# A change to a kernel

A Trainium2 kernel in Tile for eight cores. Each change is traced through the code before it is run; then its result is given, and at the end why.

## The inputs

From the reference program:

~~~python
kernel_name = 'mk_adaln_ffn_d1_seqx_r4_4a0a41'
~~~

The reference program's inputs, by name, type and shape, before any split over the cores:

~~~text
x: bfloat16 [2, 1024, 256]
cond_1024: bfloat16 [2, 256]
L0_cond_Wx: bfloat16 [256, 256]
L0_cond_Wh: bfloat16 [256, 256]
L0_cond_b: bfloat16 [256]
L0_ffn_gate_w: bfloat16 [8, 256]
L0_ffn_wg: bfloat16 [8, 1024, 256]
L0_ffn_wu: bfloat16 [8, 1024, 256]
L0_ffn_wd: bfloat16 [8, 256, 1024]
~~~

## The kernel

This version passes the check below.

~~~python
import concourse.bass as bass
from concourse import mybir
from concourse.libnrt import (
    PhysicalAddress,
    get_dma_mask_from_physical,
    logical_to_physical_core_id,
)
from concourse.masks import make_identity
BF = mybir.dt.bfloat16
FH = mybir.dt.float16
F32 = mybir.dt.float32
ACT = mybir.ActivationFunctionType
OP = mybir.AluOpType
AX = mybir.AxisListType
L = 4
NG = 6
WARM = L * (NG - 1)
HALO = 32
TT = 128
XC = HALO + TT
CAP = 96
BIG = 256
NARM = 128
def input_shard_spec():
    return {}
def _peer(arm, rank):
    base = arm.logical - arm.logical % 8
    phys = logical_to_physical_core_id(base + rank, arm.node_id_4, trn_type="TRN2")
    legal = get_dma_mask_from_physical(int(arm) % 128, phys)
    return PhysicalAddress.from_phys(phys, node_id=arm.node_id_4), legal
def _pick(legal, first, n):
    out, k = 0, 0
    engines = [e for e in range(16) if legal >> e & 1]
    for i in range(n):
        out |= 1 << engines[(first + i) % len(engines)]
    return out
def _die_exchange(tc, cc, sem, done, dst, src):
    for arm in tc.SwitchCoreId([mybir.EngineType.Pool], n=NARM):
        me = arm.logical % 8
        die = me & 4
        tr = []
        for j in range(4):
            pa, legal = _peer(arm, die + j)
            mask = 0xF << (4 * j)
            assert mask & legal == mask
            tr.append(
                bass.RemoteDMATransfer(
                    dma_engine_mask=mask,
                    srcs=[bass.Src(src(j))],
                    dsts=[bass.Dst(dst(me & 3), rid=pa.rid, pnc=pa.pnc, write_sem=sem.sem)],
                )
            )
        cc.remote_dma_fused(tr, local_sem=done)
ROWS = {
    0: [(0, 0, 96, 0)],
    1: [(0, 96, 32, 0), (1, 0, 64, 32)],
    2: [(1, 64, 64, 0), (2, 0, 32, 64)],
    3: [(2, 32, 96, 0)],
}
def _return_rows(tc, cc, sem, done, dst, src, to):
    share = 16 // len(to)
    for arm in tc.SwitchCoreId([mybir.EngineType.Pool], n=NARM):
        me = arm.logical % 8
        die = me & 4
        tr = []
        for n, j in enumerate(to):
            pa, legal = _peer(arm, die + j)
            first = n * share
            for m, (t, p0, rows, q0) in enumerate(ROWS[j]):
                cnt = share if len(ROWS[j]) == 1 else share * (1 if rows == 32 else 3) // 4
                mask = ((1 << cnt) - 1) << first
                first += cnt
                assert mask & legal == mask
                tr.append(
                    bass.RemoteDMATransfer(
                        dma_engine_mask=mask,
                        srcs=[bass.Src(src(t, p0, rows))],
                        dsts=[bass.Dst(dst(me & 3, q0, rows), rid=pa.rid, pnc=pa.pnc, write_sem=sem.sem)],
                    )
                )
        cc.remote_dma_fused(tr, local_sem=done)
def kernel(tc, ins, outs):
    nc = tc.nc
    E = mybir.EngineType
    with (
        tc.sbuf_pool(name="sb", bufs=1) as sb,
        tc.sbuf_pool(name="wk", bufs=3) as wk,
        tc.psum_pool(name="pa", bufs=4) as pa,
        tc.psum_pool(name="pb", bufs=4) as pb,
        tc.manual_schedule(engines={E.PE, E.Activation, E.DVE, E.SP}),
    ):
        _body(tc, nc, ins, outs[0], sb, wk, pa, pb)
def _body(tc, nc, ins, out, sb, wk, pa, pb):
    x, cond = ins["x"], ins["cond_1024"]
    Wx_d, Wh_d, b_d = ins["L0_cond_Wx"], ins["L0_cond_Wh"], ins["L0_cond_b"]
    gw_d, wg_d, wu_d, wd_d = (
        ins["L0_ffn_gate_w"],
        ins["L0_ffn_wg"],
        ins["L0_ffn_wu"],
        ins["L0_ffn_wd"],
    )
    recv = [sb.tile([128, 4, 2, CAP], FH, name=f"recv{e}") for e in range(2)]
    yrecv = [sb.tile([CAP, 4, 256], BF, name=f"yrecv{e}") for e in range(2)]
    obuf = [[sb.tile([128, 2, 256], BF, name=f"obuf{q}{b}") for b in range(2)] for q in range(4)]
    Wx = sb.tile([128, 2, 256], BF, name="Wx")
    nc.sync.dma_start(out=Wx[:], in_=Wx_d.rearrange("(k p) h -> p k h", p=128))
    Wh = sb.tile([128, 2, 256], BF, name="Wh")
    nc.sync.dma_start(out=Wh[:], in_=Wh_d.rearrange("(k p) h -> p k h", p=128))
    pid_a = nc.scalar.partition_id()
    xh = sb.tile([HALO, 2, 256], BF, name="xh")
    hoff = nc.scalar.snap(((pid_a + 7) & 7) * TT + (TT - HALO))
    nc.scalar.dma_start(
        out=xh[:], in_=x[:, bass.ds(hoff, HALO), :].rearrange("b p d -> p b d")
    )
    xm = sb.tile([128, 2, 256], BF, name="xm")
    nc.scalar.dma_start(
        out=xm[:], in_=x[:, bass.ds(pid_a * TT, TT), :].rearrange("b p d -> p b d")
    )
    dumb = sb.tile([128, 512], BF, name="dumb")
    nc.vector.memset(dumb[:], 0.0)
    warm = sb.tile([128, 1], F32, name="warm")
    nc.vector.memset(warm[:], 0.0)
    nc.scalar.activation(warm[:], warm[:], ACT.Silu)
    def warm_pe(n):
        dps = pa.tile([128, 512], F32, name="dps", tag="A")
        for i in range(n):
            nc.tensor.matmul(dps[:], lhsT=dumb[:, 0:128], rhs=dumb[:], start=True, stop=True)
    warm_pe(7)
    identb = sb.tile([128, 128], BF, name="identb")
    make_identity(nc, identb[:])
    brow = sb.tile([1, 256], BF, name="brow")
    nc.gpsimd.dma_start(out=brow[:], in_=b_d[None, :])
    small = sb.tile([2, 256], BF, name="small")
    nc.gpsimd.dma_start(out=small[:], in_=cond[:, :])
    gw = sb.tile([8, 256], BF, name="gw")
    nc.gpsimd.dma_start(out=gw[:], in_=gw_d[:, :])
    pid_s = nc.sync.partition_id()
    j_s = nc.sync.snap((pid_s & 3) * 2)
    wn = {}
    for e in range(2):
        for kind, d in ((0, wg_d), (1, wu_d)):
            t = sb.tile([128, 8, 256], BF, name=f"wn{kind}{e}")
            nc.sync.dma_start(
                out=t[:],
                in_=d[bass.ds(j_s + e, 1), :, :].rearrange("o (i p) h -> p (o i) h", p=128),
            )
            wn[kind, e] = t
        t = sb.tile([128, 2, 1024], BF, name=f"wn2{e}")
        nc.sync.dma_start(
            out=t[:],
            in_=wd_d[bass.ds(j_s + e, 1), :, :].rearrange("o (t p) i -> p (o t) i", p=128),
        )
        wn[2, e] = t
    cm = sb.tile([128, 2, 8], F32, name="cm")
    nc.vector.memset(cm[:], 0.0)
    nc.vector.memset(cm[:, 0, 1:8], 1.0)
    nc.vector.memset(cm[:, 1, 0:1], 1.0)
    ind = sb.tile([128, 2, XC], BF, name="ind")
    nc.vector.memset(ind[:], 0.0)
    nc.vector.memset(ind[0:1, :, :], 1.0)
    h0x = sb.tile([128, 2, 3], BF, name="h0x")
    nc.vector.memset(h0x[:], 0.0)
    aug = sb.tile([128, 256], BF, name="aug")
    nc.vector.memset(aug[:], 0.0)
    pid_v = nc.vector.partition_id()
    masks = sb.tile([128, 2], F32, name="masks")
    nc.vector.tensor_copy(masks[:], cm[:, :, bass.ds(pid_v, 1)].rearrange("p a b -> p (a b)"))
    nc.vector.tensor_scalar(
        ind[0:1, :, 0:HALO], ind[0:1, :, 0:HALO], masks[0:1, 0:1], None, op0=OP.mult
    )
    nc.vector.scalar_tensor_tensor(
        ind[0:3, :, HALO], identb[0:3, 1:3], masks[0:3, 1:2], ind[0:3, :, HALO],
        op0=OP.mult, op1=OP.add,
    )
    tri = sb.tile([128, 128], BF, name="tri")
    nc.gpsimd.memset(tri[:], 1.0)
    nc.gpsimd.affine_select(
        out=tri[:], in_=tri[:], pattern=[[1, 128]], compare_op=OP.is_gt, fill=0.0,
        base=0, channel_multiplier=-1,
    )
    nc.gpsimd.affine_select(
        out=tri[:], in_=tri[:], pattern=[[1, 128]], compare_op=OP.not_equal, fill=-float(BIG),
        base=0, channel_multiplier=-1,
    )
    ones = sb.tile([128, 128], BF, name="ones")
    nc.gpsimd.memset(ones[:], 1.0)
    iota_i = sb.tile([128, 4, CAP], mybir.dt.int32, name="iota_i")
    nc.gpsimd.iota(iota_i[:], pattern=[[0, 4], [1, CAP]], base=-BIG, channel_multiplier=0)
    iota1 = sb.tile([128, 4, CAP], BF, name="iota1")
    nc.gpsimd.tensor_copy(iota1[:], iota_i[:])
    for q in range(4):
        for b in range(2):
            nc.gpsimd.memset(obuf[q][b][:], 0.0)
    tp0 = pb.tile([128, 2, 2], BF, name="tp0", tag="B")
    for k in range(2):
        nc.tensor.transpose(tp0[:, k, :], small[0:2, k * 128 : (k + 1) * 128], identb[0:2, 0:2])
    nc.vector.tensor_copy(h0x[:, :, 1:3], tp0[:])
    xT = sb.tile([128, 2, 2, XC], BF, name="xT")
    tp = pb.tile([128, 2, 2, TT], BF, name="tpx", tag="B")
    for k in range(2):
        for b in range(2):
            nc.tensor.transpose(tp[:, k, b, :], xm[:, b, k * 128 : (k + 1) * 128], identb[:])
    nc.vector.tensor_copy(xT[:, :, :, HALO:XC], tp[:])
    tph = pb.tile([128, 2, 2, HALO], BF, name="tph", tag="B")
    for k in range(2):
        for b in range(2):
            nc.tensor.transpose(
                tph[:, k, b, :], xh[:, b, k * 128 : (k + 1) * 128], identb[0:HALO, 0:HALO]
            )
    nc.scalar.activation(xT[:, :, :, 0:HALO], tph[:], ACT.Copy, scale=masks[:, 0:1])
    aps = pb.tile([3, 256], F32, name="aps", tag="B")
    for k in range(2):
        nc.tensor.matmul(aps[:], lhsT=h0x[:, k, :], rhs=Wh[:, k, :], start=(k == 0), stop=False)
    nc.tensor.matmul(aps[:], lhsT=identb[0:1, 0:3], rhs=brow[:], start=False, stop=True)
    nc.scalar.copy(aug[0:3, :], aps[:])
    def prefill(g):
        ps = pa.tile([128, 2, 2 * TT], F32, name="ps", tag="A")
        w0 = HALO - WARM + L * g
        jobs = []
        for src_ in (0, 1, 2):
            for m in range(2):
                ms = slice(m * 128, (m + 1) * 128)
                o = ps[:, m, :].rearrange("p (b t) -> p b t", b=2)
                if src_ < 2:
                    lhsT, rhs = Wx[:, src_, ms], xT[:, src_, :, w0 : w0 + TT]
                else:
                    lhsT, rhs = aug[:, ms], ind[:, :, w0 : w0 + TT]
                def job(o=o, lhsT=lhsT, rhs=rhs, first=(src_ == 0 and m == 0)):
                    nc.tensor.matmul(o, lhsT=lhsT, rhs=rhs, start=first, stop=False, skip_group_check=True)
                jobs.append(job)
        return ps, jobs
    ps, jobs = prefill(0)
    for jb in jobs[:4]:
        jb()
    for jb in jobs[4:]:
        jb()
    gwT = sb.tile([128, 2, 8], BF, name="gwT")
    tpg = pb.tile([128, 2, 8], BF, name="tpg", tag="B")
    for k in range(2):
        nc.tensor.transpose(tpg[:, k, :], gw[:, k * 128 : (k + 1) * 128], identb[0:8, 0:8])
    nc.vector.tensor_copy(gwT[:], tpg[:])
    identh = sb.tile([128, 128], FH, name="identh")
    nc.vector.tensor_copy(identh[:], identb[:])
    wT = [sb.tile([128, 2, 2, 1024], BF, name=f"wT{kind}") for kind in range(3)]
    wdT = wT[2][:].rearrange("p e q (i h) -> p e (q i) h", h=256)
    def wprep():
        for e in range(2):
            for kind in range(3):
                for q in range(2):
                    tpw = pb.tile([128, 1024], BF, name="tpw", tag="B")
                    for n in range(8):
                        if kind < 2:
                            src_ = wn[kind, e][:, n, q * 128 : (q + 1) * 128]
                        else:
                            it = q * 4 + n // 2
                            src_ = wn[2, e][:, n % 2, it * 128 : (it + 1) * 128]
                        nc.tensor.transpose(tpw[:, n * 128 : (n + 1) * 128], src_, identb[:])
                        if n == 7:
                            nc.vector.tensor_copy(wT[kind][:, e, q, :], tpw[:])
                        yield
    wp = wprep()
    hT = sb.tile([128, 2, 2 * TT], FH, name="hT")
    hw = sb.tile([128, 2, 64], FH, name="hw")
    hs = None
    nxt = None
    for g in range(NG):
        for s in range(L):
            pv = ps[:].rearrange("p m (c s) -> p m c s", s=L)[:, :, :, s]
            if hs is not None:
                for m in range(2):
                    for k in range(2):
                        nc.tensor.matmul(
                            pv[:, m, :], lhsT=Wh[:, k, m * 128 : (m + 1) * 128],
                            rhs=hs[:, k, :], start=False, stop=(k == 1),
                            skip_group_check=True,
                        )
            if g == NG - 2 and s == L - 1:
                hs = hw[:]
            elif g < NG - 1:
                ht = wk.tile([128, 2, 64], FH, name="ht")
                hs = ht[:]
            else:
                hs = hT[:].rearrange("p m (c s) -> p m c s", s=L)[:, :, :, s]
            nc.scalar.activation(hs, pv, ACT.Tanh)
            if g + 1 < NG:
                if s == 0:
                    nxt, jobs = prefill(g + 1)
                for jb in jobs[2 * s : 2 * s + 2]:
                    jb()
            if g + s > 0:
                for _ in range(7 if s == L - 1 or g == NG - 1 else 3):
                    next(wp, None)
        ps = nxt
    for _ in wp:
        pass
    lg = pb.tile([128, 2, 8], F32, name="lg", tag="B")
    for b in range(2):
        for k in range(2):
            nc.tensor.matmul(
                lg[:, b, :], lhsT=hT[:, k, b * TT : (b + 1) * TT], rhs=gwT[:, k, :],
                start=(b == 0 and k == 0), stop=(k == 1), skip_group_check=True,
            )
    th = pb.tile([128, 2, 256], FH, name="th", tag="B")
    for b in range(2):
        for k in range(2):
            nc.tensor.transpose(
                th[:, b, k * 128 : (k + 1) * 128], hT[:, k, b * TT : (b + 1) * TT], identh[:]
            )
    m8 = sb.tile([128, 2, 8], F32, name="m8")
    for b in range(2):
        nc.vector.max(m8[:, b, :], lg[:, b, :])
    sel = sb.tile([128, 2, 8], BF, name="sel")
    nc.vector.tensor_tensor(
        sel[:], lg[:], m8[:, :, 1:2].to_broadcast([128, 2, 8]), op=OP.is_ge
    )
    cnt = pb.tile([128, 2, 8], F32, name="cnt", tag="B")
    nc.tensor.matmul(cnt[:, 0, :], lhsT=tri[:], rhs=sel[:, 0, :], start=True, stop=True, skip_group_check=True)
    nc.tensor.matmul(cnt[:, 1, :], lhsT=tri[:], rhs=sel[:, 1, :], start=False, stop=False, skip_group_check=True)
    nc.tensor.matmul(cnt[:, 1, :], lhsT=ones[:], rhs=sel[:, 0, :], start=False, stop=True, skip_group_check=True)
    warm_pe(1)
    htok = sb.tile([128, 2, 256], FH, name="htok")
    nc.scalar.copy(htok[:], th[:])
    warm_pe(2)
    P = [sb.tile([128, 2, 4, CAP], BF, name=f"P{par}") for par in range(2)]
    disp = [sb.tile([128, 4, 2, CAP], FH, name=f"disp{par}") for par in range(2)]
    def one_hot(par, b):
        nc.vector.tensor_tensor(
            P[par][:, b],
            iota1[:],
            cnt[:, b, :].rearrange("p (j e) -> p j e", e=2)[:, :, par : par + 1].to_broadcast([128, 4, CAP]),
            op=OP.is_equal,
        )
    def dispatch(par):
        dps_ = [pa.tile([128, 4, CAP], F32, name="dp", tag="A") for k in range(2)]
        for b in range(2):
            for k in range(2):
                nc.tensor.matmul(
                    dps_[k][:].rearrange("p e s -> p (e s)"),
                    lhsT=htok[:, b, k * 128 : (k + 1) * 128],
                    rhs=P[par][:, b].rearrange("p e s -> p (e s)"),
                    start=(b == 0), stop=(b == 1),
                )
        nc.scalar.copy(disp[par][:, :, 0, :], dps_[0][:])
        return lambda: nc.vector.tensor_copy(disp[par][:, :, 1, :], dps_[1][:])
    one_hot(0, 0)
    one_hot(0, 1)
    evac = dispatch(0)
    one_hot(1, 0)
    evac()
    one_hot(1, 1)
    dispatch(1)()
    is1 = sb.tile([128, 2, 8], F32, name="is1")
    nc.vector.tensor_tensor(
        is1[:], lg[:], m8[:, :, 0:1].to_broadcast([128, 2, 8]), op=OP.is_ge
    )
    dl = sb.tile([128, 2], F32, name="dl")
    nc.vector.tensor_sub(dl[:], m8[:, :, 0], m8[:, :, 1])
    th1 = sb.tile([128, 2], F32, name="th1")
    nc.scalar.activation(th1[:], dl[:], ACT.Tanh, scale=0.5)
    w2 = sb.tile([128, 2], F32, name="w2")
    nc.vector.tensor_scalar(w2[:], th1[:], -0.5, 0.5, op0=OP.mult, op1=OP.add)
    wt = sb.tile([128, 2, 8], F32, name="wt")
    wtb = sb.tile([128, 2, 8], BF, name="wtb")
    for b in range(2):
        nc.vector.tensor_scalar(wt[:, b, :], is1[:, b, :], th1[:, b : b + 1], None, op0=OP.mult)
        nc.vector.scalar_tensor_tensor(
            wtb[:, b, :], sel[:, b, :], w2[:, b : b + 1], wt[:, b, :], op0=OP.mult, op1=OP.add
        )
    Pw = [sb.tile([128, 2, 4, CAP], BF, name=f"Pw{par}") for par in range(2)]
    PT = [sb.tile([CAP, 4, 2, TT], BF, name=f"PT{par}") for par in range(2)]
    def combine_weights(par, b):
        nc.vector.tensor_tensor(
            Pw[par][:, b],
            P[par][:, b],
            wtb[:, b, :].rearrange("p (j e) -> p j e", e=2)[:, :, par : par + 1].to_broadcast([128, 4, CAP]),
            op=OP.mult,
        )
    def combine_matrix(par):
        tpp = pb.tile([CAP, 4, 2, TT], BF, name="tpp", tag="B")
        for j in range(4):
            for b in range(2):
                nc.tensor.transpose(tpp[:, j, b, :], Pw[par][:, b, j, :], identb[:])
        nc.scalar.copy(PT[par][:, 0:2], tpp[:, 0:2])
        nc.vector.tensor_copy(PT[par][:, 2:4], tpp[:, 2:4])
    groups = [list(range(8))]
    with tc.collective(
        replica_groups=groups,
        shared_outs=[t[:] for t in recv + yrecv + sum(obuf, [])],
        sems=13,
    ) as cc:
        s_d0, s_d1, s_y0, s_y1, s_done, *s_o = cc.sems
        for par, s_d in ((0, s_d0), (1, s_d1)):
            _die_exchange(
                tc, cc, s_d, s_done,
                lambda r, par=par: recv[par][:, r].rearrange("p k s -> p (k s)"),
                lambda j, par=par: disp[par][:, j].rearrange("p k s -> p (k s)"),
            )
        N = 4 * CAP
        hid = [sb.tile([128, 8, N], BF, name=f"hid{e}") for e in range(2)]
        def gate_up(e, it):
            G = pa.tile([128, N], F32, name="G", tag="A")
            U = pa.tile([128, N], F32, name="U", tag="A")
            for kind, ps_ in ((0, G), (1, U)):
                for k in range(2):
                    nc.tensor.matmul(
                        ps_[:], lhsT=wT[kind][:, e, k, it * 128 : (it + 1) * 128],
                        rhs=recv[e][:, :, k, :], start=(k == 0), stop=(k == 1),
                    )
            sg = wk.tile([128, N], BF, name="sg")
            nc.scalar.activation(sg[:], G[:], ACT.Silu)
            nc.vector.tensor_mul(hid[e][:, it, :], U[:], sg[:])
        def down(e, t):
            yp = pb.tile([128, 256], F32, name="yp", tag="B")
            for it in range(8):
                nc.tensor.matmul(
                    yp[:], lhsT=hid[e][:, it, t * 128 : (t + 1) * 128], rhs=wdT[:, e, it, :],
                    start=(it == 0), stop=(it == 7),
                )
            nc.scalar.copy(ysend[e][:, t, :], yp[:])
        def give_back(e, sem, to):
            _return_rows(
                tc, cc, sem, s_done,
                lambda r, q0, rows, e=e: yrecv[e][q0 : q0 + rows, r, :],
                lambda t, p0, rows, e=e: ysend[e][p0 : p0 + rows, t, :],
                to=to,
            )
        ysend = [sb.tile([128, 3, 256], BF, name=f"ysend{e}") for e in range(2)]
        cc.wait_inc(s_d0, 16, acquire=[recv[0][:]])
        for it in range(8):
            gate_up(0, it)
            if it in (1, 3, 4, 6):
                n = (1, 3, 4, 6).index(it)
                combine_weights(n // 2, n % 2)
        cc.wait_inc(s_d1, 16, acquire=[recv[1][:]])
        gate_up(1, 0)
        down(0, 0)
        combine_matrix(0)
        down(0, 1)
        for it in range(1, 8):
            gate_up(1, it)
        down(0, 2)
        give_back(0, s_y0, range(4))
        ops = [pb.tile([128, 256], F32, name="op_", tag="B") for b in range(2)]
        for b in range(2):
            nc.tensor.matmul(ops[b][:], lhsT=identb[:], rhs=xm[:, b, :], start=True, stop=False)
        down(1, 0)
        down(1, 1)
        give_back(1, s_y1, (0, 1))
        down(1, 2)
        give_back(1, s_y1, (2, 3))
        combine_matrix(1)
        cc.wait_inc(s_y0, 16, acquire=[yrecv[0][:]])
        for e in range(2):
            if e == 1:
                cc.wait_inc(s_y1, 32, acquire=[yrecv[1][:]])
            for b in range(2):
                for j in range(4):
                    nc.tensor.matmul(
                        ops[b][:], lhsT=PT[e][:, j, b, :], rhs=yrecv[e][:, j, :],
                        start=False, stop=(e == 1 and j == 3),
                    )
        osend = [sb.tile([128, 256], BF, name=f"osend{b}") for b in range(2)]
        nc.vector.tensor_copy(osend[0][:], ops[0][:])
        nc.scalar.copy(osend[1][:], ops[1][:])
        for b in range(2):
            for arm in tc.SwitchCoreId([mybir.EngineType.Pool], n=NARM):
                me = arm.logical % 8
                pa0, legal = _peer(arm, 0)
                q = me // 2
                tr = [
                    bass.RemoteDMATransfer(
                        dma_engine_mask=_pick(legal, 0, 8),
                        srcs=[bass.Src(osend[b][:])],
                        dsts=[bass.Dst(obuf[q][b][:, me % 2], rid=pa0.rid, pnc=pa0.pnc, write_sem=s_o[2 * q + b].sem)],
                    )
                ]
                cc.remote_dma_fused(tr, local_sem=s_done)
                if me == 0:
                    for q in (0, 2, 1, 3):
                        cc.wait_inc(s_o[2 * q + b], 16, acquire=[obuf[q][b][:]])
        cc.wait_inc(
            s_done, 5 * 16 + 2 * 8,
            acquire_for_writing=[t[:] for t in disp + ysend + osend],
            block_collective=True,
        )
    for q in (0, 2, 1, 3):
        for b in range(2):
            eng = nc.sync if b == 0 else nc.scalar
            eng.dma_start(
                out=out[b, q * 256 : (q + 1) * 256, :].rearrange("(r p) d -> p r d", p=128),
                in_=obuf[q][b][:],
            )
~~~

## The check

Each version is built for the chip and then run in the instruction-level simulator with its race detector on. The run must end, and the outputs must be finite and agree with the reference within bounds. A version can fail by a data race, a semaphore race, a deadlock, NaN or inf, wrong values, a read of memory that it has not written, or a refusal by the build. The simulator fills memory that was never written with NaN and refuses most reads of bytes that still belong to an earlier tile. Tile gives a tile its slot at its first write; tiles of one tag take their slots in the order in which the code first writes them, while other ready work may be reordered; a deadlock over slots is found when the kernel is built.

## Change 1, to the kernel above

~~~diff
--- before.py
+++ after.py
@@ -13,11 +13,13 @@
 OP = mybir.AluOpType
 AX = mybir.AxisListType
 L = 4
-NG = 6
-WARM = L * (NG - 1)
+WARM = 18
+STEPS = WARM + L
+NG = -(-STEPS // L)
 HALO = 32
 TT = 128
-XC = HALO + TT
+XC = HALO + TT + L
+MAX_DEFECT = 2.0 ** -8
 CAP = 96
 BIG = 256
 NARM = 128
@@ -79,6 +81,140 @@
                     )
                 )
         cc.remote_dma_fused(tr, local_sem=done)
+def _dense_expert(tc, nc, d, er, hTs, wcol, acc, wn, wT, hidd, pa, wk, identb):
+    for kind in range(2):
+        nc.sync.dma_start(
+            out=wn[kind][:], in_=d[kind][bass.ds(er, 1), :, :].rearrange("o (i p) h -> p (o i) h", p=128)
+        )
+    nc.sync.dma_start(
+        out=wn[2][:], in_=d[2][bass.ds(er, 1), :, :].rearrange("o (t p) i -> p (o t) i", p=128)
+    )
+    for kind in range(3):
+        for q in range(2):
+            tpw = pa.tile([128, 1024], BF, name="tpwd", tag="A")
+            for n in range(8):
+                if kind < 2:
+                    src_ = wn[kind][:, n, q * 128 : (q + 1) * 128]
+                else:
+                    it = q * 4 + n // 2
+                    src_ = wn[2][:, n % 2, it * 128 : (it + 1) * 128]
+                nc.tensor.transpose(tpw[:, n * 128 : (n + 1) * 128], src_, identb[:])
+            nc.vector.tensor_copy(wT[kind][:, 0, q, :], tpw[:])
+    wdT = wT[2][:, 0].rearrange("p q (i h) -> p (q i) h", h=256)
+    for it in range(8):
+        ps_ = []
+        for kind in range(2):
+            p_ = pa.tile([128, 256], F32, name="GU"[kind] + "d", tag="A")
+            for k in range(2):
+                nc.tensor.matmul(
+                    p_[:], lhsT=wT[kind][:, 0, k, it * 128 : (it + 1) * 128], rhs=hTs[:, k, :],
+                    start=(k == 0), stop=(k == 1),
+                )
+            ps_.append(p_)
+        sgd = wk.tile([128, 256], BF, name="sgd")
+        nc.scalar.activation(sgd[:], ps_[0][:], ACT.Silu)
+        nc.vector.tensor_mul(hidd[:, it, :], ps_[1][:], sgd[:])
+    for b in range(2):
+        yp = pa.tile([128, 256], F32, name="ypd", tag="A")
+        for it in range(8):
+            nc.tensor.matmul(
+                yp[:], lhsT=hidd[:, it, b * 128 : (b + 1) * 128], rhs=wdT[:, it, :],
+                start=(it == 0), stop=(it == 7),
+            )
+        nc.vector.scalar_tensor_tensor(
+            acc[:, b, :], yp[:], wcol(b), acc[:, b, :], op0=OP.mult, op1=OP.add
+        )
+def _exact(tc, nc, sb, pa, pb, wk, t, x, out, d, wn, wT, hidd):
+    Wx, Wh, brow, ones, gwT, h0x, identb, cm = t
+    Wh32 = sb.tile([128, 2, 256], F32, name="Wh32")
+    nc.vector.tensor_copy(Wh32[:], Wh[:])
+    hc = sb.tile([128, 2, 2], F32, name="hc")
+    nc.vector.tensor_copy(hc[:], h0x[:, :, 1:3])
+    io8 = sb.tile([128, 8], mybir.dt.int32, name="io8")
+    nc.gpsimd.iota(io8[:], pattern=[[1, 8]], base=0, channel_multiplier=0)
+    io8f = sb.tile([128, 8], F32, name="io8f")
+    nc.vector.tensor_copy(io8f[:], io8[:])
+    xb = sb.tile([128, 2, 256], BF, name="xb")
+    xTf = sb.tile([128, 2, 256], BF, name="xTf")
+    XW = sb.tile([128, 2, 2, 128], F32, name="XW")
+    hTf = sb.tile([128, 2, 2, 128], FH, name="hTf")
+    m8f = sb.tile([128, 2, 8], F32, name="m8f")
+    lsf = sb.tile([128, 2, 8], F32, name="lsf")
+    ix = sb.tile([128, 2, 8], mybir.dt.uint32, name="ix")
+    ixf = sb.tile([128, 2, 8], F32, name="ixf")
+    pr = sb.tile([128, 2, 3], F32, name="pr")
+    cw = sb.tile([128, 2, 8], F32, name="cw")
+    one2 = sb.tile([128, 2, 8], F32, name="one2")
+    acc = sb.tile([128, 2, 256], F32, name="acc2")
+    ob = sb.tile([128, 2, 256], BF, name="ob")
+    with tc.For_i(0, 8, 1) as i:
+        nc.sync.dma_start(
+            out=xb[:], in_=x[:, bass.ds(i * TT, TT), :].rearrange("b p d -> p b d")
+        )
+        tp = pb.tile([128, 2, 256], BF, name="tpf", tag="B")
+        for k in range(2):
+            for b in range(2):
+                nc.tensor.transpose(
+                    tp[:, k, b * TT : (b + 1) * TT], xb[:, b, k * 128 : (k + 1) * 128], identb[:]
+                )
+        nc.vector.tensor_copy(xTf[:], tp[:])
+        for m in range(2):
+            ms = slice(m * 128, (m + 1) * 128)
+            px = pa.tile([128, 256], F32, name="px", tag="A")
+            for k in range(2):
+                nc.tensor.matmul(px[:], lhsT=Wx[:, k, ms], rhs=xTf[:, k, :], start=(k == 0), stop=False)
+            for b in range(2):
+                nc.tensor.matmul(
+                    px[:, b * TT : (b + 1) * TT], lhsT=brow[:, ms], rhs=ones[0:1, :],
+                    start=False, stop=(b == 1), skip_group_check=True,
+                )
+            nc.vector.tensor_copy(XW[:, m].rearrange("p b t -> p (b t)"), px[:])
+        with tc.For_i(0, TT, 1) as tt:
+            pz = pa.tile([128, 2, 2], F32, name="pz", tag="A")
+            for m in range(2):
+                for k in range(2):
+                    nc.tensor.matmul(
+                        pz[:, m, :], lhsT=Wh32[:, k, m * 128 : (m + 1) * 128], rhs=hc[:, k, :],
+                        start=(m == 0 and k == 0), stop=(k == 1), skip_group_check=True,
+                    )
+            z = wk.tile([128, 2, 2], F32, name="z")
+            nc.vector.tensor_add(z[:, :, :, None], pz[:, :, :, None], XW[:, :, :, bass.ds(tt, 1)])
+            nc.scalar.activation(hc[:], z[:], ACT.Tanh)
+            nc.vector.tensor_copy(hTf[:, :, :, bass.ds(tt, 1)], hc[:, :, :, None])
+        lgf = pb.tile([128, 2, 8], F32, name="lgf", tag="B")
+        for b in range(2):
+            for k in range(2):
+                nc.tensor.matmul(
+                    lgf[:, b, :], lhsT=hTf[:, k, b, :], rhs=gwT[:, k, :],
+                    start=(b == 0 and k == 0), stop=(k == 1), skip_group_check=True,
+                )
+        nc.vector.tensor_copy(lsf[:], lgf[:])
+        for b in range(2):
+            nc.vector.max(m8f[:, b, :], lsf[:, b, :])
+            nc.vector.max_index(ix[:, b, :], m8f[:, b, :], lsf[:, b, :])
+        nc.vector.tensor_copy(ixf[:], ix[:])
+        nc.vector.tensor_sub(pr[:, :, 0], m8f[:, :, 0], m8f[:, :, 1])
+        nc.scalar.activation(pr[:, :, 0], pr[:, :, 0], ACT.Tanh, scale=0.5)
+        nc.vector.tensor_scalar(pr[:, :, 1], pr[:, :, 0], 0.5, 0.5, op0=OP.mult, op1=OP.add)
+        nc.vector.tensor_scalar(pr[:, :, 2], pr[:, :, 0], -0.5, 0.5, op0=OP.mult, op1=OP.add)
+        for b in range(2):
+            nc.vector.tensor_scalar(
+                one2[:, b, :], io8f[:], ixf[:, b, 1:2], pr[:, b, 2:3], op0=OP.is_equal, op1=OP.mult
+            )
+            nc.vector.tensor_scalar(
+                cw[:, b, :], io8f[:], ixf[:, b, 0:1], pr[:, b, 1:2], op0=OP.is_equal, op1=OP.mult
+            )
+        nc.vector.tensor_add(cw[:], cw[:], one2[:])
+        nc.vector.memset(acc[:], 0.0)
+        with tc.For_i(0, 8, 1) as e:
+            _dense_expert(
+                tc, nc, d, e, hTf[:].rearrange("p k b t -> p k (b t)"),
+                lambda b: cw[:, b, bass.ds(e, 1)], acc, wn, wT, hidd, pa, wk, identb,
+            )
+        nc.vector.tensor_add(ob[:], acc[:], xb[:])
+        nc.sync.dma_start(
+            out=out[:, bass.ds(i * TT, TT), :].rearrange("b p d -> p b d"), in_=ob[:]
+        )
 def kernel(tc, ins, outs):
     nc = tc.nc
     E = mybir.EngineType
@@ -102,6 +238,7 @@
     recv = [sb.tile([128, 4, 2, CAP], FH, name=f"recv{e}") for e in range(2)]
     yrecv = [sb.tile([CAP, 4, 256], BF, name=f"yrecv{e}") for e in range(2)]
     obuf = [[sb.tile([128, 2, 256], BF, name=f"obuf{q}{b}") for b in range(2)] for q in range(4)]
+    chkb = sb.tile([128, 8, 12], FH, name="chkb")
     Wx = sb.tile([128, 2, 256], BF, name="Wx")
     nc.sync.dma_start(out=Wx[:], in_=Wx_d.rearrange("(k p) h -> p k h", p=128))
     Wh = sb.tile([128, 2, 256], BF, name="Wh")
@@ -184,6 +321,7 @@
     )
     ones = sb.tile([128, 128], BF, name="ones")
     nc.gpsimd.memset(ones[:], 1.0)
+    nc.gpsimd.memset(chkb[:], 0.0)
     iota_i = sb.tile([128, 4, CAP], mybir.dt.int32, name="iota_i")
     nc.gpsimd.iota(iota_i[:], pattern=[[0, 4], [1, CAP]], base=-BIG, channel_multiplier=0)
     iota1 = sb.tile([128, 4, CAP], BF, name="iota1")
@@ -196,11 +334,12 @@
         nc.tensor.transpose(tp0[:, k, :], small[0:2, k * 128 : (k + 1) * 128], identb[0:2, 0:2])
     nc.vector.tensor_copy(h0x[:, :, 1:3], tp0[:])
     xT = sb.tile([128, 2, 2, XC], BF, name="xT")
+    nc.gpsimd.memset(xT[:, :, :, HALO + TT :], 0.0)
     tp = pb.tile([128, 2, 2, TT], BF, name="tpx", tag="B")
     for k in range(2):
         for b in range(2):
             nc.tensor.transpose(tp[:, k, b, :], xm[:, b, k * 128 : (k + 1) * 128], identb[:])
-    nc.vector.tensor_copy(xT[:, :, :, HALO:XC], tp[:])
+    nc.vector.tensor_copy(xT[:, :, :, HALO : HALO + TT], tp[:])
     tph = pb.tile([128, 2, 2, HALO], BF, name="tph", tag="B")
     for k in range(2):
         for b in range(2):
@@ -263,34 +402,35 @@
     hw = sb.tile([128, 2, 64], FH, name="hw")
     hs = None
     nxt = None
-    for g in range(NG):
-        for s in range(L):
-            pv = ps[:].rearrange("p m (c s) -> p m c s", s=L)[:, :, :, s]
-            if hs is not None:
-                for m in range(2):
-                    for k in range(2):
-                        nc.tensor.matmul(
-                            pv[:, m, :], lhsT=Wh[:, k, m * 128 : (m + 1) * 128],
-                            rhs=hs[:, k, :], start=False, stop=(k == 1),
-                            skip_group_check=True,
-                        )
-            if g == NG - 2 and s == L - 1:
-                hs = hw[:]
-            elif g < NG - 1:
-                ht = wk.tile([128, 2, 64], FH, name="ht")
-                hs = ht[:]
-            else:
-                hs = hT[:].rearrange("p m (c s) -> p m c s", s=L)[:, :, :, s]
-            nc.scalar.activation(hs, pv, ACT.Tanh)
-            if g + 1 < NG:
-                if s == 0:
-                    nxt, jobs = prefill(g + 1)
-                for jb in jobs[2 * s : 2 * s + 2]:
-                    jb()
-            if g + s > 0:
-                for _ in range(7 if s == L - 1 or g == NG - 1 else 3):
-                    next(wp, None)
-        ps = nxt
+    for n in range(STEPS):
+        g, s = divmod(n, L)
+        pv = ps[:].rearrange("p m (c s) -> p m c s", s=L)[:, :, :, s]
+        if hs is not None:
+            for m in range(2):
+                for k in range(2):
+                    nc.tensor.matmul(
+                        pv[:, m, :], lhsT=Wh[:, k, m * 128 : (m + 1) * 128],
+                        rhs=hs[:, k, :], start=False, stop=(k == 1),
+                        skip_group_check=True,
+                    )
+        if n == WARM - 1:
+            hs = hw[:]
+        elif n < WARM:
+            ht = wk.tile([128, 2, 64], FH, name="ht")
+            hs = ht[:]
+        else:
+            hs = hT[:].rearrange("p m (c s) -> p m c s", s=L)[:, :, :, n - WARM]
+        nc.scalar.activation(hs, pv, ACT.Tanh)
+        if g + 1 < NG:
+            if s == 0:
+                nxt, jobs = prefill(g + 1)
+            for jb in jobs[2 * s : 2 * s + 2]:
+                jb()
+        if n > 0:
+            for _ in range(7 if s == L - 1 else 4):
+                next(wp, None)
+        if s == L - 1:
+            ps = nxt
     for _ in wp:
         pass
     lg = pb.tile([128, 2, 8], F32, name="lg", tag="B")
@@ -342,6 +482,7 @@
                 )
         nc.scalar.copy(disp[par][:, :, 0, :], dps_[0][:])
         return lambda: nc.vector.tensor_copy(disp[par][:, :, 1, :], dps_[1][:])
+    tot = pb.tile([128, 8], F32, name="tot", tag="B")
     one_hot(0, 0)
     one_hot(0, 1)
     evac = dispatch(0)
@@ -349,6 +490,8 @@
     evac()
     one_hot(1, 1)
     dispatch(1)()
+    for b in range(2):
+        nc.tensor.matmul(tot[:], lhsT=ones[:], rhs=sel[:, b, :], start=(b == 0), stop=(b == 1))
     is1 = sb.tile([128, 2, 8], F32, name="is1")
     nc.vector.tensor_tensor(
         is1[:], lg[:], m8[:, :, 0:1].to_broadcast([128, 2, 8]), op=OP.is_ge
@@ -366,6 +509,15 @@
         nc.vector.scalar_tensor_tensor(
             wtb[:, b, :], sel[:, b, :], w2[:, b : b + 1], wt[:, b, :], op0=OP.mult, op1=OP.add
         )
+    wl = sb.tile([128, 2, 8], F32, name="wl")
+    nc.vector.scalar_tensor_tensor(
+        wl[:], cnt[:], float(CAP - BIG), wtb[:], op0=OP.is_ge, op1=OP.mult
+    )
+    over = sb.tile([1, 16], mybir.dt.int32, name="over")
+    nc.vector.tensor_scalar(over[:, 0:8], tot[0:1, :], float(CAP), None, op0=OP.is_gt)
+    tmax = sb.tile([1, 1], F32, name="tmax")
+    nc.vector.tensor_reduce(tmax[:], tot[0:1, :], axis=AX.X, op=OP.max)
+    nc.vector.tensor_scalar(over[:, 8:9], tmax[:], float(CAP), None, op0=OP.is_gt)
     Pw = [sb.tile([128, 2, 4, CAP], BF, name=f"Pw{par}") for par in range(2)]
     PT = [sb.tile([CAP, 4, 2, TT], BF, name=f"PT{par}") for par in range(2)]
     def combine_weights(par, b):
@@ -385,10 +537,10 @@
     groups = [list(range(8))]
     with tc.collective(
         replica_groups=groups,
-        shared_outs=[t[:] for t in recv + yrecv + sum(obuf, [])],
-        sems=13,
+        shared_outs=[t[:] for t in recv + yrecv + sum(obuf, []) + [chkb]],
+        sems=14,
     ) as cc:
-        s_d0, s_d1, s_y0, s_y1, s_done, *s_o = cc.sems
+        s_d0, s_d1, s_y0, s_y1, s_c, s_done, *s_o = cc.sems
         for par, s_d in ((0, s_d0), (1, s_d1)):
             _die_exchange(
                 tc, cc, s_d, s_done,
@@ -425,12 +577,67 @@
                 to=to,
             )
         ysend = [sb.tile([128, 3, 256], BF, name=f"ysend{e}") for e in range(2)]
+        dd = sb.tile([128, 2, 2, 31], F32, name="dd")
+        chk = sb.tile([128, 12], FH, name="chk")
+        hwv = hw[:].rearrange("p m (b c) -> p m b c", b=2)
+        hTv = hT[:].rearrange("p m (b c s) -> p m b c s", b=2, s=L)[:, :, :, :, L - 1]
+        def check(n):
+            if n == 0:
+                nc.vector.tensor_sub(dd[:], hwv[:, :, :, 1:], hTv[:, :, :, 0:31])
+                nc.vector.tensor_tensor(chk[:, 1:3], m8[:, :, 1], m8[:, :, 2], op=OP.is_equal)
+            elif n == 1:
+                nc.vector.tensor_reduce(
+                    chk[:, 0:1], dd[:], axis=AX.XYZ, op=OP.max, apply_absolute_value=True
+                )
+                nc.vector.memset(chk[:, 3:4], 0.0)
+            elif n == 2:
+                nc.vector.tensor_copy(
+                    chk[:, 4:8].rearrange("p (m b) -> p m b", b=2), hwv[:, :, :, 0]
+                )
+                nc.vector.tensor_copy(
+                    chk[:, 8:12].rearrange("p (m b) -> p m b", b=2), hTv[:, :, :, 31]
+                )
+            else:
+                for arm in tc.SwitchCoreId([mybir.EngineType.Pool], n=NARM):
+                    me = arm.logical % 8
+                    pa0, legal = _peer(arm, 0)
+                    tr = [
+                        bass.RemoteDMATransfer(
+                            dma_engine_mask=_pick(legal, 0, 4),
+                            srcs=[bass.Src(chk[:])],
+                            dsts=[bass.Dst(chkb[:, me], rid=pa0.rid, pnc=pa0.pnc, write_sem=s_c.sem)],
+                        )
+                    ]
+                    cc.remote_dma_fused(tr, local_sem=s_done)
+                    if me == 0:
+                        cc.wait_inc(s_c, 32, acquire=[chkb[:]])
+        bd = sb.tile([128, 7, 4], F32, name="bd")
+        fl = sb.tile([128, 2], F32, name="fl")
+        okb = sb.tile([128, 1], BF, name="okb")
+        bad = sb.tile([1, 1], mybir.dt.int32, name="bad")
+        def verdict(n):
+            if n == 0:
+                nc.vector.tensor_sub(bd[:], chkb[:, 1:8, 4:8], chkb[:, 0:7, 8:12])
+                nc.vector.tensor_reduce(
+                    fl[:, 0:1], bd[:], axis=AX.XY, op=OP.max, apply_absolute_value=True
+                )
+            elif n == 1:
+                nc.vector.tensor_reduce(fl[:, 1:2], chkb[:, :, 0:3], axis=AX.XY, op=OP.max)
+            elif n == 2:
+                nc.vector.tensor_max(fl[:, 0:1], fl[:, 0:1], fl[:, 1:2])
+                nc.vector.tensor_scalar(okb[:], fl[:, 0:1], MAX_DEFECT, None, op0=OP.is_le)
+            else:
+                okn = pb.tile([1, 1], F32, name="okn", tag="B")
+                nc.tensor.matmul(okn[:], lhsT=okb[:], rhs=ones[:, 0:1], start=True, stop=True)
+                nc.vector.tensor_scalar(bad[:], okn[:], 127.5, None, op0=OP.is_lt)
         cc.wait_inc(s_d0, 16, acquire=[recv[0][:]])
         for it in range(8):
             gate_up(0, it)
             if it in (1, 3, 4, 6):
                 n = (1, 3, 4, 6).index(it)
                 combine_weights(n // 2, n % 2)
+            if it in (0, 2, 5, 7):
+                check((0, 2, 5, 7).index(it))
         cc.wait_inc(s_d1, 16, acquire=[recv[1][:]])
         gate_up(1, 0)
         down(0, 0)
@@ -438,6 +645,8 @@
         down(0, 1)
         for it in range(1, 8):
             gate_up(1, it)
+            if it >= 4:
+                verdict(it - 4)
         down(0, 2)
         give_back(0, s_y0, range(4))
         ops = [pb.tile([128, 256], F32, name="op_", tag="B") for b in range(2)]
@@ -449,6 +658,27 @@
         down(1, 2)
         give_back(1, s_y1, (2, 3))
         combine_matrix(1)
+        dW = (wg_d, wu_d, wd_d)
+        wn0 = [wn[kind, 0] for kind in range(3)]
+        hidd = sb.tile([128, 8, 256], BF, name="hidd")
+        any_over = nc.values_load(over[0:1, 8:9], min_val=0, max_val=1)
+        with tc.If(any_over > 0):
+            accl = sb.tile([128, 2, 256], F32, name="accl")
+            nc.vector.memset(accl[:], 0.0)
+            with tc.For_i(0, 8, 1) as eo:
+                this = nc.values_load(over[0:1, bass.ds(eo, 1)], min_val=0, max_val=1)
+                with tc.If(this > 0):
+                    _dense_expert(
+                        tc, nc, dW, eo, hT[:], lambda b: wl[:, b, bass.ds(eo, 1)],
+                        accl, wn0, wT, hidd, pa, wk, identb,
+                    )
+            acclb = sb.tile([128, 2, 256], BF, name="acclb")
+            nc.vector.tensor_copy(acclb[:], accl[:])
+            for b in range(2):
+                nc.tensor.matmul(
+                    ops[b][:], lhsT=identb[:], rhs=acclb[:, b, :], start=False, stop=False,
+                    skip_group_check=True,
+                )
         cc.wait_inc(s_y0, 16, acquire=[yrecv[0][:]])
         for e in range(2):
             if e == 1:
@@ -479,8 +709,8 @@
                     for q in (0, 2, 1, 3):
                         cc.wait_inc(s_o[2 * q + b], 16, acquire=[obuf[q][b][:]])
         cc.wait_inc(
-            s_done, 5 * 16 + 2 * 8,
-            acquire_for_writing=[t[:] for t in disp + ysend + osend],
+            s_done, 5 * 16 + 4 + 2 * 8,
+            acquire_for_writing=[t[:] for t in disp + ysend + osend + [chk]],
             block_collective=True,
         )
     for q in (0, 2, 1, 3):
@@ -490,3 +720,8 @@
                 out=out[b, q * 256 : (q + 1) * 256, :].rearrange("(r p) d -> p r d", p=128),
                 in_=obuf[q][b][:],
             )
+    is_bad = nc.values_load(bad[0:1, 0:1], min_val=0, max_val=1)
+    with tc.If(is_bad > 0):
+        _exact(
+            tc, nc, sb, pa, pb, wk, (Wx, Wh, brow, ones, gwT, h0x, identb, cm), x, out, dW, wn0, wT, hidd
+        )
~~~

### Trace

1. Hunks in order.
- Constants: `WARM = 18`, `STEPS` 22, `NG` 6, `XC` 164, `MAX_DEFECT`.
- New functions `_dense_expert` (pool tags A and sgd) and `_exact` (tags A, B and z, three loops, two of them inside the first).
- New `chkb` [128,8,12] fp16, zeroed on GpSimd and added to `shared_outs`.
- `xT` gains four columns and a memset; the slice of its DVE copy is now written `HALO : HALO + TT`.
- The recurrence is rewritten over `n`.
- `tot` is a new tag-B PSUM tile; `wl`, `over`, `tmax` are new.
- `sems=14`, with a new `s_c`.
- `check(0..3)` and `verdict(0..3)` are woven into the gate/up loops; `okn` is a tag-B tile.
- An `If` on `any_over` sits inside the collective; an `If` on `is_bad` comes after it.
- The `s_done` count grows by 4.

2. Recurrence indices. STEPS = 22 gives NG = -(-22//4) = 6. `w0` = 32-18+4g: 14 for g=0, 22 for g=2, 34 for g=5. The last window is 34..161, inside XC = 164. Columns 160 and 161 come from `nc.gpsimd.memset(xT[:, :, :, HALO + TT :], 0.0)`, and `ind` is written over its whole XC. No unwritten column is read. At n=0 `hs` is None. At n=17 `hs = hw[:]`. For n=18..21, `hT` gets positions 0..3.
 At n=21, g=5 and s=1: chunk c reads column 34+4c+1, which is token 4c+3, the column written at position 3. At n=18, g=4 and s=2 gives column 14+16+2+4c = 32+4c, token 4c. Alignment holds.

3. Is the prefill complete at each group change? Jobs 0..5 are issued at s=0,1,2 and `if s == L - 1: ps = nxt` runs at n=3,7,11,15,19. Group 5 has no successor, so `nxt` is not touched there. The weight generator has 2*3*2*8 = 96 yields. The loop asks for 5*7 + 16*4 = 99, and `for _ in wp` drains any rest. Every `wT` part is written.

4. Does shortening the warm-up spoil values? Warm-up goes from 20 steps to 18. The recurrence already passed with a truncated history, so it contracts on these inputs. Two steps fewer leaves a slightly larger remainder. If it exceeded 2^-8 the fallback would recompute everything. The numbers of the inputs are not printed, so some residue of doubt stays.

5. PSUM slots, tag B, four slots. The first writes run lg, th, cnt, tot, then yp, tpp, yp, okn, yp, ops0, ops1, yp and so on. `lg` is last read by `is1`, `cnt` by `wl`, and `tot` by `over` and `tmax`. All of these stand in DVE program order ahead of the collective. `th` is released by the `htok` copy. `yp` for down(0,0) takes the slot of a tile whose readers need nothing later. With both `ops` live, two slots remain for `yp` and `tpp`. `_dense_expert` uses only tag A, where G and U of gate_up(1,7) have their readers behind them. No slot cycle forms.

6. Operand legality. `wl` takes `cnt` from PSUM and `wtb` from SBUF: one PSUM tensor input. `is1`-style reads are unchanged. `over` reads `tot[0:1, :]` and writes int32 to SBUF. `okn` is a [1,1] product of two bf16 [128,1] operands. The GpSimd memsets touch SBUF only. The `chk[:, 0:1]` output of a reduction is fp16: is this a low-precision accumulation? The op is `max`, which returns one of its inputs and sums nothing, and the running precision is fp32. The Trainium skill does not say how the builder checks it; a refusal would be odd for a maximum. In `_exact`, Wh32 and hc are both fp32, and each output fits one bank (px 1 KiB, tpf 1 KiB, tpwd 2 KiB).

7. Overflow logic. An accepted choice has `cnt` = rank-256. The test `is_ge` against 96-256 = -160 catches rank >= 96, and unselected entries have `wtb` = 0. `over[:, 0:8]` and `over[:, 8:9]` are written, and columns 9..15 are never read. With 256 tokens and two choices over eight experts the mean is 64. The former kernel dropped rows over 96 and passed, so the `If` is most likely skipped. If taken, `wT[...][:, 0]` is overwritten only after all `down` calls, and each `ops` bank receives `start=False` matmuls inside its open group.

8. Defect views. `hw` holds token 4c-1 for chunk c and `hTv` holds token 4c+3. `hwv[..., 1:]` against `hTv[..., 0:31]` therefore compares equal tokens, with shape [128,2,2,31] on both sides. Across cores, `chkb[:, 1:8, 4:8]` (chunk 0, token -1) is set against `chkb[:, 0:7, 8:12]` (chunk 31, last token). `chk` columns: 1:3 in check(0), 0 and 3 in check(1), 4:12 in check(2). All twelve are written before check(3) sends them.

9. Semaphores. `sems=14` unpacks as six names plus eight `s_o`. Each sender uses `_pick(legal, 0, 4)`. By the convention visible in `s_o` (two senders times 8 engines = 16), eight senders times 4 = 32, and `cc.wait_inc(s_c, 32` asks for the full count. So a partial count, which the Trainium skill's DMA page warns says nothing about which bytes have landed, cannot meet it. `s_done`: two exchanges of 16, the first return 16, two later returns 16 each, then 4, then 2*8; this equals `5 * 16 + 4 + 2 * 8`. The source `chk` is in `acquire_for_writing`.

10. Can the `s_c` wait hang core 0? Every core sends `chk` after its own gate_up(0,7). That needs only `recv[0]`, whose senders have already issued both exchanges. No core needs a return or a later message from core 0 before sending `chk`, so core 0's wait ends. The verdict on DVE starts at gate_up(1,4), behind that wait.

11. Do cores 1..7 read `chkb` safely? They never wait on `s_c`, but every destination is core 0's `chkb`, so their copy holds only the memset zeros. Then `fl` = 0, `okb` = 1, `okn` = 128, and `bad` = 0. On core 0 the acquire in the arm covers all of `chkb`. The senders' slices `chkb[:, me]` are disjoint.

12. Control flow. `bad` comes from `okn` < 127.5, so it is 0 when all 128 partitions pass. A tie of second and third logits would set it; exact equality in fp32 is unlikely. The fallback writes `out` after the ordinary stores; both are accesses to `out` in one dependency-tracked program. `Wx, Wh, brow, ones, gwT, h0x, identb` all live in the single-buffer pool and are written early. How the builder treats loops inside the collective is not in the printed lines.

13. Weighing. Space growth is small against 208 KiB. No race, slot cycle or unwritten read was found. The riskiest new access is DVE's read of `chkb` on core 0, closed by `cc.wait_inc(s_c, 32, acquire=[chkb[:]])`. Remaining doubt lies with builder checks on the runtime blocks and with the shorter warm-up. The forecast is that the version passes.

Verdict before the run: it passes the check (chance of passing: 75 in 100).

### Result

The version passed the check.

## Why change 1 passed

A near version deadlocked:

~~~text
concourse.bass_interp.DeadlockException: Deadlock detected!
Tile tpw_1706 (needed by I-1676, BassTileLoopBlock from kernel.py::668) is waiting for a slot of tag 'B' of pool 'pb' (bufs=4); only 2 of that tag's slots are held (by op__1355, op__1356), but this control-flow block can't start until as many are free as its body uses.
If the tiles on a line above must be live at the same time, raise bufs= for their tag or give some of them another tag.
Core 0, ins I-1859, InstTensorCopy from kernel.py::676 deadlocked waiting for instruction I-1857, InstTensorScalarPtr from kernel.py::124 to complete in instruction I-1859
[cut]
~~~

From that version to this one:

~~~diff
--- before.py
+++ after.py
@@ -82,5 +82,5 @@
                 )
         cc.remote_dma_fused(tr, local_sem=done)
-def _dense_expert(tc, nc, d, er, hTs, wcol, acc, wn, wT, hidd, pa, pb, wk, identb):
+def _dense_expert(tc, nc, d, er, hTs, wcol, acc, wn, wT, hidd, pa, wk, identb):
     for kind in range(2):
         nc.sync.dma_start(
@@ -92,5 +92,5 @@
     for kind in range(3):
         for q in range(2):
-            tpw = pb.tile([128, 1024], BF, name="tpw", tag="B")
+            tpw = pa.tile([128, 1024], BF, name="tpwd", tag="A")
             for n in range(8):
                 if kind < 2:
@@ -116,5 +116,5 @@
         nc.vector.tensor_mul(hidd[:, it, :], ps_[1][:], sgd[:])
     for b in range(2):
-        yp = pb.tile([128, 256], F32, name="ypd", tag="B")
+        yp = pa.tile([128, 256], F32, name="ypd", tag="A")
         for it in range(8):
             nc.tensor.matmul(
@@ -210,5 +210,5 @@
             _dense_expert(
                 tc, nc, d, e, hTf[:].rearrange("p k b t -> p k (b t)"),
-                lambda b: cw[:, b, bass.ds(e, 1)], acc, wn, wT, hidd, pa, pb, wk, identb,
+                lambda b: cw[:, b, bass.ds(e, 1)], acc, wn, wT, hidd, pa, wk, identb,
             )
         nc.vector.tensor_add(ob[:], acc[:], xb[:])
@@ -671,5 +671,5 @@
                     _dense_expert(
                         tc, nc, dW, eo, hT[:], lambda b: wl[:, b, bass.ds(eo, 1)],
-                        accl, wn0, wT, hidd, pa, pb, wk, identb,
+                        accl, wn0, wT, hidd, pa, wk, identb,
                     )
             acclb = sb.tile([128, 2, 256], BF, name="acclb")
~~~

The riskiest place is the overflow block inside the collective. When it is reached, `ops[0]` and `ops[1]` each hold an open tag `B` accumulation. The `osend` copies free them only after the block, so two of the four slots of `pb` cannot be released earlier.

The message states the deciding rule: a control-flow block "can't start until as many are free as its body uses". In the near version `_dense_expert` took `tpw` and `ypd` from tag `B`. The message names `tpw_1706`, the loop block and the two holders `op__1355` and `op__1356`. The block wanted more than the two remaining slots, while the `ops` waited for code behind the block. Skipping the `If` at run time is no help, because slots are assigned whether or not it is taken. By the hunk headers, I-1859 at line 676 is the `acclb` copy, which follows the stuck loop, and I-1857 at line 124 is the `acc` update inside it.

Here `tpwd` and `ypd` use `tag="A"`. The last `G` and `U` are read by the `Silu` activation and `tensor_mul` of `gate_up(1, 7)`, both ahead of the block, so all four slots of `pa` can come free. `_exact` does use tag `B`, but only after the `osend` copies have read `ops`.

On a chip. No chip run of this version is shown, and a pass in the simulator leaves that open.

The trace in hindsight. The forecast was right. Step 5 decided it: two `ops` hold tag `B`, and "`_dense_expert` uses only tag A". It did not state the block-start rule, which only the message gives.

Step 10 is false in "whose senders have already issued both exchanges": a full `s_d0` shows only the first exchange. "Every core sends `chk` after its own gate_up(0,7)" is the order of the code, not what holds the send: it needs `chk`, last written by check(2) after gate_up(0,5). Step 10 also treats `cc.wait_inc(s_c, 32` as a wait that core 0 sits in. The call only declares the count and holds no engine; core 0's later accesses to `chkb` wait, the first being the read in verdict(0). Step 11's "They never wait on `s_c`" is false: the join pads the other arms to 32, and later `chkb` reads wait for it.

Step 4 and step 7's skipped `If` rested on unprinted inputs. The pass settles the builder doubt. Whether the fallbacks ran is not shown, so it does not settle whether the shorter warm-up would have passed without `_exact`.

To carry over. When a change adds an `If` or loop that allocates PSUM tiles, count the slots of each tag held by tiles live across the block, and check that the rest covers as many as the body uses tiles of that tag (at most the tag's `bufs`), even if the block is rarely taken.
